# A change to a kernel

A Trainium2 kernel in raw Bass. Each change is traced through the code before it is run; then its result is given, and at the end why.

## The inputs

The reference program's inputs, by name, type and shape:

~~~text
x: float32 [8, 256, 128]
cond_1024: float32 [8, 128]
mask_BxS_ik0: int32 [8, 256]
L0_cond_norm_w: float32 [128]
L0_cond_scale_w: float32 [128, 128]
L0_cond_scale_b: float32 [128]
L0_cond_shift_w: float32 [128, 128]
L0_cond_shift_b: float32 [128]
L0_cond_qkv_w: float32 [384, 128]
L0_cond_proj_w: float32 [128, 128]
L0_cond_proj_b: float32 [128]
L0_cond_mlp_w1: float32 [1024, 128]
L0_cond_mlp_b1: float32 [1024]
L0_cond_mlp_w2: float32 [128, 512]
L0_cond_mlp_b2: float32 [128]
~~~

## The kernel

This version passes the check below. Parts that the changes do not touch are left out, as marked.

~~~python
from contextlib import ExitStack
import concourse.bass as bass
from concourse import mybir
F32 = mybir.dt.float32
F32R = mybir.dt.float32r
BF16 = mybir.dt.bfloat16
I32 = mybir.dt.int32
U32 = mybir.dt.uint32
ALU = mybir.AluOpType
ACT = mybir.ActivationFunctionType
AX = mybir.AxisListType
C = 128
B, N = 8, 256
TOK = B * N
H, D = 16, 8
MLP = 4 * C
G = H // 2
CH = 512
NC = TOK // CH
BC = CH // N
KT = N // 128
WARM = (8, 6)
VW = D + 1
V_AT = 16
V_WINDOW = V_AT + VW
EPS = 1e-6
MASKED = -float(2 ** 100)
ONES_BF16 = 0x3F803F80
Q_PARTS = [0, 0, 0, 1, 1, 2]
K_PARTS = [0, 1, 2, 0, 1, 0]
SLOTS = len(Q_PARTS)
PITCH = 8
HEAD_ROWS = D * PITCH
ROW_MASK = 55
ROW_MAX = 62
STACK_DMAS = 2 * SLOTS + BC
FIRST_DMAS = SLOTS + 1
STACKS = 3
HALVES = 2 * B
UNITS = B * G
PIECES = [(0, 1), (1, 1), (2, 2), (4, 2), (6, 2)]
NP = len(PIECES)
PART_BUFFERS = [0, 0, 1, 2, 0]
MEAN_BANKS = [3, 4, 3, 4, 7]
QK_BANKS = [(5, 6), (7, 4), (5, 6), (5, 6), (7, 6)]
V_BANKS = [6, 7, 7, 5]
TINY = float(2 ** -63)
PRE_Q = (-1, -1, 1, 4, 8)
PRE_K = (-1, -1, 2, 6, 8)
PRE_V = (-1, 3, 5, 7)
PRE_NORM = (-1, -1, -1, 0, 2)
PRE_REST_Q = (-1, -1, 2, 5, 8)
PRE_REST_K = (-1, -1, 3, 7, 9)
MT = MLP // C
LEAD = 8
P_LN_SUM, P_INVERSE_SUM, P_OVER_SUM, P_PROJECT, P_SQUARE, P_MEAN, P_LN_NORM, P_INVERSE_NORM, P_NORM, P_SHIFT, \
    P_SECOND_PART = (7, 8, 9, 11, 12, 15, 15, 16, 18, 20, 23)
RING = 3
RING_TURNS = 2
LAG = 2
AT_INVERSE_SUM, AT_OVER_SUM, AT_PROJECT, AT_RESIDUAL, AT_SQUARE, AT_MEAN, AT_GUARD, AT_INVERSE_NORM, AT_NORM, \
    AT_SHIFT, AT_SECOND_PART = (3, 3, 5, 5, 6, 7, 7, 8, 8, 9, 9)
OUT_LAG = 3
EARLY = NC - 2
K_OVER_SUM, K_SQUARE, K_PARTS_H2 = (3, 4, 6)
W_STEPS = (4, 5, 6, 7, 9, 10)
P_PROJECT_LATE, P_MEAN_LATE, P_LN_LATE = (10, 12, 13)
SPLIT_PAIRS = NC * MLP // C - 2
GB = OUT_LAG + 1
V_NORM, V_SCALE_B, V_SHIFT_B, V_PROJ_B, V_B2, V_B1 = 0, 1, 2, 3, 4, 5
NVEC = V_B1 + 2 * MLP // C
def turn_position(k):
    return 4 * k + 4
def project_position(c):
    return BC * G * (c + 1) + LEAD + (P_PROJECT if c < EARLY else P_PROJECT_LATE)
def square_position(c):
    return BC * G * (c + 1) + LEAD + (P_MEAN if c < EARLY else P_MEAN_LATE)
def ring_items():
    items = []
    for p in range(UNITS + LEAD):
        if p < UNITS:
            items += [("scores", p, 0), ("scores", p, 1)]
        items += [("turn", k) for k in range(RING_TURNS) if turn_position(k) == p]
        items += [("project", c) for c in range(NC - 1) if project_position(c) == p]
        items += [("square", c) for c in range(EARLY, NC - 1) if square_position(c) == p]
    return items
ITEMS = ring_items()
SLOTS_MLP = list(range(AT_PROJECT + 1)) + ["project"] + list(range(AT_PROJECT + 1, AT_MEAN + 1)) + ["square"] + \
    list(range(AT_MEAN + 1, NC * MT))
def piece_columns(e):
    first, count = PIECES[e]
    return first // BC, slice(first % BC * N, (first % BC + count) * N)
def batches_until(e):
    return PIECES[e][0] + PIECES[e][1]
def piece_of(b):
    return b if b < BC else b // BC + 1
def item(*what):
    return ITEMS.index(what)
def drained(n):
    return n + 1
def turn_bank(k):
    return 6 + k // 2 % 2
def square_bank(c):
    return 6 + (BC * (c + 1)) % 2
def build(nc, x_t, small, mask, front_w, back_w, out_t):
    o_rows = nc.dram_tensor("o_rows", [B, 2, 4, 32, N], F32).ap()
    ctx = ExitStack()
    with ctx:
        def sb(name, shape, dt=F32):
            return ctx.enter_context(nc.sbuf_tensor(name, shape, dt))
        def sem(name):
            return ctx.enter_context(nc.semaphore(name))
# ... lines 113 to 117 left out
        scale_w, shift_w, qkv_w = front[:, 0:C], front[:, C:2 * C], front[:, 2 * C:5 * C]
        back = sb("back", [C, C + 3 * MLP])
        proj_w, w_mlp = back[:, 0:C], back[:, C:C + 3 * MLP]
        mean_w = sb("mean_w", [C, C])
        ones = sb("ones", [B, C])
# ... lines 123 to 157 left out
        xn2 = o_den
        out_sb = o_num
        sig_x1, gated = h, rs
        silu = xn
        h2_hi = sb("h2_hi", [C, G // 2, CH], F32R)
        h2_lo = sb("h2_lo", [C, G // 2, CH], F32R)
        w_parts = sb("w_parts", [C, 6, CH], F32R)
        with ExitStack() as stacks:
            k_stack = stacks.enter_context(nc.sbuf_tensor("k_stack", [C, STACKS, G, CH], BF16))
            q_stack = stacks.enter_context(nc.sbuf_tensor("q_stack", [C, STACKS, G, CH], BF16))
        gated_hi = sb("gated_hi", [C, G // 2, CH], F32R)
        gated_lo = sb("gated_lo", [C, G // 2, CH], F32R)
        bank = ctx.enter_context(nc.psum_tensor("bank", [C, 8, CH], F32))
        s_in = sem("s_in")
# ... lines 172 to 238 left out
        s_gated_hi = sem("s_gated_hi")
        s_gated_lo = sem("s_gated_lo")
        s_w2 = sem("s_w2")
        s_out = sem("s_out")
        s_store = sem("s_store")
        def words_of(rows):
            return rows.bitcast(F32).rearrange("p (s t) -> p s t", t=CH)
        block = ctx.enter_context(nc.Block())
        @block.sync
        def _(sp):
            def load_x(e):
                t = slice(PIECES[e][0] * N, batches_until(e) * N)
                sp.dma_start(x_sb[:, t], x_t[:, t]).then_inc(s_x[e], 16)
            load_x(0)
# ... lines 253 to 259 left out
            def ones_rows(i):
                sp.wait_ge(s_fill_q[i], 1)
                sp.dma_start(q_stack[ROW_MASK:C:HEAD_ROWS, i, :, :],
                             ones_row[:, :].unsqueeze(1).to_broadcast([1, 2 * G, CH])).then_inc(s_ones[i], 16)
            def mask_rows(b):
                c, at = b // BC, b % BC * N
                sp.dma_start(k_stack[ROW_MASK:C:HEAD_ROWS, c % STACKS, :, at:at + N],
                             mask_add[b:b + 1, :].unsqueeze(1).to_broadcast([1, 2 * G, N])).then_inc(s_stack[piece_of(b)], 16)
            def part_rows(e, j, stack, side, slots):
                c, at = piece_columns(e)
                for slot in range(SLOTS):
                    if slots[slot] == j:
                        sp.dma_start(stack[slot:C:PITCH, c % STACKS, :, at],
                                     parts[:, PART_BUFFERS[e], side, j, at]).then_inc(s_stack[e], 16)
            def first_stacks(b):
                for j in range(3):
                    sp.wait_ge((s_part0, s_split, s_last)[j][0], b + 1)
                    part_rows(b, j, q_stack, 0, Q_PARTS)
            def stacks_of(e, j):
                if j == 0:
                    c = PIECES[e][0] // BC
                    if c >= STACKS:
                        sp.wait_ge(s_b, 2 * BC * G * (c - STACKS + 1))
                    else:
                        ones_rows(c)
                        sp.wait_ge(s_fill_k[c], 1)
# ... lines 286 to 291 left out
            def store_outputs(b):
                sp.wait_ge(s_od, b + 1)
                sp.dma_start(o_rows[b].rearrange("q j r t -> (j r) q t"),
                             o_sb[:, b % 2, :].rearrange("r (q t) -> r q t", q=2)).then_inc(s_ow[b % 2], 16)
            def load_outputs(b):
                sp.wait_ge(s_ow[b % 2], 16 * (b // 2 + 1))
                c, at = divmod(b, BC)
                rows = o_rows[b].rearrange("q j (s r) t -> (q j s) r t", s=2)
                sp.dma_start(o_den[:, c, at * N:(at + 1) * N],
                             rows[:, D:D + 1, :].to_broadcast([H, D, N])).then_inc(
                                 s_or[c] if c < NC - 1 else s_last_den[at], 16)
                sp.dma_start(o_num[:, c, at * N:(at + 1) * N], rows[:, 0:D, :]).then_inc(s_or[c], 16)
            sp.wait_ge(s_const, 7)
# ... lines 305 to 322 left out
            for b in range(B):
                c, at = b // BC, (b % BC) * N
                sp.wait_ge(s_out, b + 1)
                sp.dma_start(out_t[:, b * N:(b + 1) * N], out_sb[:, c, at:at + N]).then_inc(s_store, 16)
            sp.wait_ge(s_store, 16 * B)
        @block.gpsimd
        def _(pool):
# ... lines 330 to 342 left out
            def second_part(e, i):
                c, at = piece_columns(e)
                pool.wait_ge(s_rest[i], e + 1)
                nc.gpsimd.tensor_copy(parts[:, PART_BUFFERS[e], i, 1, at], rest[:, c % 2, i, at]).then_inc(s_split[i], 1)
            def third_part(e, i):
                c, at = piece_columns(e)
                pool.wait_ge(s_split[i], e + 1)
                nc.gpsimd.tensor_tensor(parts[:, PART_BUFFERS[e], i, 2, at], rest[:, c % 2, i, at],
                                        parts[:, PART_BUFFERS[e], i, 1, at], ALU.subtract).then_inc(s_last[i], 1)
            def later_parts(e):
                for i in range(2):
                    second_part(e, i)
                for i in range(2):
                    third_part(e, i)
            def over_sum(c):
                pool.wait_ge(s_rec, 2 * c + 2)
                nc.gpsimd.tensor_tensor(o_num[:, c, :], o_num[:, c, :], o_den[:, c, :], ALU.mult).then_inc(s_on, 1)
            def square_2(c):
                pool.wait_ge(s_ad, drained(item("project", c)))
                if c >= 1:
                    pool.wait_ge(s_squares, c)
                nc.gpsimd.tensor_tensor(sq2_early, y[:, c, :], y[:, c, :], ALU.mult).then_inc(s_sq2_early, 1)
                pool.wait_ge(s_sq2_early, c + 1)
                nc.gpsimd.tensor_copy(h2_hi[:, c, :], sq2_early).then_inc(s_sq2_hi, 1)
                pool.wait_ge(s_sq2_hi, c + 1)
                nc.gpsimd.tensor_tensor(h2_lo[:, c, :], sq2_early, h2_hi[:, c, :].bitcast(F32),
                                        ALU.subtract).then_inc(s_sq2_lo, 1)
            def parts_h2(c):
                pool.wait_ge(s_h2_whole, BC * (c + 1))
                nc.gpsimd.tensor_copy(h2_hi[:, c, :], h2[:, c, :]).then_inc(s_h2_early, 1)
                pool.wait_ge(s_h2_early, c + 1)
                nc.gpsimd.tensor_tensor(h2_lo[:, c, :], h2[:, c, :], h2_hi[:, c, :].bitcast(F32),
                                        ALU.subtract).then_inc(s_h2_lo_early, 1)
            def w_part(n):
                i, second = divmod(n, 2)
                w = w_mlp[:, i * CH:(i + 1) * CH]
                if n == 0:
                    pool.wait_ge(s_wb, 16)
                if second:
                    pool.wait_ge(s_w_parts, 2 * i + 1)
                    nc.gpsimd.tensor_tensor(w_parts[:, 3 + i, :], w, w_parts[:, i, :].bitcast(F32),
                                            ALU.subtract).then_inc(s_w_parts, 1)
                else:
                    nc.gpsimd.tensor_copy(w_parts[:, i, :], w).then_inc(s_w_parts, 1)
            def first_k_stack(b, j):
                pool.wait_ge((s_part0, s_split, s_last)[j][1], b + 1)
                for slot in range(SLOTS):
                    if K_PARTS[slot] == j:
                        pool.dma_start(k_stack[slot:C:PITCH, 0, :, b * N:(b + 1) * N],
                                       parts[:, 0, 1, j, b * N:(b + 1) * N]).then_inc(s_first_k[b], 16)
# ... lines 393 to 402 left out
            for k in range(HALVES):
                pool.wait_ge(s_ad, drained(item("scores", 4 * k + 3, 1)))
                if k >= 2:
                    pool.wait_ge(*((s_a, item("turn", k - 2) + 1) if k - 2 < RING_TURNS else
                                   (s_turn, k - 2 - RING_TURNS + 1)))
                neg = neg_max[:, k % 2, :, :, :]
# ... lines 409 to 415 left out
                if k in W_STEPS:
                    w_part(W_STEPS.index(k))
                pool.wait_ge(*((s_ad, drained(item("turn", k))) if k < RING_TURNS else (s_turned, k - RING_TURNS + 1)))
                c, at = divmod(k // 2, BC)
                q0 = 4 * (k % 2)
# ... lines 421 to 432 left out
                for c in range(EARLY):
                    if k == 4 * (c + 1) + K_OVER_SUM:
                        over_sum(c)
                    if k == 4 * (c + 1) + K_PARTS_H2:
                        parts_h2(c)
            for n in range(SPLIT_PAIRS):
                pool.wait_ge(s_gated_hi, n + 1)
                if n >= GB:
                    pool.wait_ge(s_w2, n - GB + 1)
                nc.gpsimd.tensor_tensor(gated_lo[:, n % GB, :], gated[:, n % GB, :], gated_hi[:, n % GB, :].bitcast(F32),
                                        ALU.subtract).then_inc(s_gated_lo, 1)
        @block.tensor
        def _(pe):
            def scale_and_shift():
                pe.wait_ge(s_wa, 16)
                pe.wait_ge(s_cond, 3)
                nc.tensor.matmul(bank[:, 0, 0:B], scale_w, cond[:, :], start=True, stop=True)
                nc.tensor.matmul(bank[:, 0, B:2 * B], shift_w, cond[:, :], start=True, stop=True).then_inc(s_small, 1)
            def flags_by_channel():
                pe.wait_ge(s_const, 6)
                pe.wait_ge(s_mask, 3)
                nc.tensor.matmul(bank[:, 1, 0:B], ones[:, :], any_diag[:, :], start=True, stop=True).then_inc(s_small, 1)
            def keep_clock(n):
                for _ in range(n):
                    nc.tensor.matmul(bank[:, 7, 0:C], mean_w[:, :], mean_w[:, :], start=True, stop=True)
            def mean_square(e):
                c, at = piece_columns(e)
                pe.wait_ge(s_sq, e + 1)
                if e == 2:
                    pe.wait_ge(s_inv, 1)
                if e == 3:
                    pe.wait_ge(s_rest[1], 2)
                if e == 4:
                    pe.wait_ge(s_rest[0], 2)
                nc.tensor.matmul(bank[:, MEAN_BANKS[e], at], mean_w[:, :], sq[:, e % 3, at],
                                 start=True, stop=True).then_inc(s_ss, 1)
            def query(e):
                c, at = piece_columns(e)
                pe.wait_ge(s_h, batches_until(e))
                if e == 2:
                    pe.wait_ge(s_rest[0], 1)
                if e == 3:
                    pe.wait_ge(s_rest[0], 3)
                if e == 4:
                    pe.wait_ge(s_v_out, 3)
                nc.tensor.matmul(bank[:, QK_BANKS[e][0], at], qkv_w[:, 0:C], h[:, c % 2, at],
                                 start=True, stop=True).then_inc(s_qk, 1)
            def key(e):
                c, at = piece_columns(e)
                if e == 1:
                    pe.wait_ge(s_inv, 3)
                if e == 2:
                    pe.wait_ge(s_v_out, 1)
                if e >= 3:
                    pe.wait_ge(s_rest[1], e)
                nc.tensor.matmul(bank[:, QK_BANKS[e][1], at], qkv_w[:, C:2 * C], h[:, c % 2, at],
                                 start=True, stop=True).then_inc(s_qk, 1)
            def values(c):
# ... lines 491 to 499 left out
                for t in range(0, CH, C):
                    mm = nc.tensor.matmul(bank[:, V_BANKS[c], t:t + C], h[:, c % 2, t:t + C],
                                          qkv_w[:, 2 * C:3 * C], start=True, stop=True)
                mm.then_inc(s_v, 1)
            def ring_bank(n):
                if n >= RING:
                    pe.wait_ge(s_ad, drained(n - RING))
                return bank[:, n % RING, :]
            def query_scores(u):
                b, g = divmod(u, G)
                c, at = b // BC, (b % BC) * N
                if u % G == 0 and (b < BC or b % BC == 0):
                    e = piece_of(b)
                    pe.wait_ge(s_stack[e], 16 * (FIRST_DMAS if b < BC else STACK_DMAS))
                    if b < BC:
                        pe.wait_ge(s_first_k[b], 16 * SLOTS)
                    if b % BC == 0 and c < STACKS:
                        pe.wait_ge(s_ones[c], 16)
                    if b == 0:
                        pe.wait_ge(s_any, 1)
                scores = [ring_bank(item("scores", u, r)) for r in range(2)]
                for t in range(KT):
                    for r in range(2):
                        rows = slice(r * HEAD_ROWS, r * HEAD_ROWS + ROW_MAX)
                        mm = nc.tensor.matmul(scores[r][:, t * N:(t + 1) * N],
                                              q_stack[rows, c % STACKS, g, at + t * 128:at + (t + 1) * 128],
                                              k_stack[rows, c % STACKS, g, at:at + N], start=True, stop=True,
                                              tile_position=(r * HEAD_ROWS, 0))
                        if t == KT - 1:
                            mm.then_inc(s_a, 1)
            def turn_maxima(k):
                if k < RING_TURNS:
                    turned, done = ring_bank(item("turn", k)), s_a
                else:
                    turned, done = bank[:, turn_bank(k), :], s_turn
                    if k % 2 == 0 and k >= 4:
                        pe.wait_ge(s_od, k // 2 - 1)
                    if k % 2:
# ... lines 538 to 542 left out
                for t in range(KT):
                    mm = nc.tensor.transpose(turned[0:2 * G, t * 64:(t + 1) * 64].bitcast(BF16),
                                             max_parts[:, k % 2, t, :, :, :].rearrange("p r j g -> p (r j g)"),
                                             ident[:, :])
                mm.then_inc(done, 1)
            def project(c):
                projected = ring_bank(item("project", c))
                if c == 0:
                    pe.wait_ge(s_wb, 16)
                pe.wait_ge(s_on, c + 1)
                nc.tensor.matmul(projected, proj_w, o_num[:, c, :], start=True, stop=True).then_inc(s_a, 1)
            def mean_square_2(c):
                if c < EARLY:
                    squares, done = bank[:, square_bank(c), :], s_squares
                    pe.wait_ge(s_turned, 4 * (c + 1) + 4 - RING_TURNS + 1)
                else:
                    squares, done = ring_bank(item("square", c)), s_a
                if c < EARLY:
                    pe.wait_ge(s_sq2_hi, c + 1)
                    nc.tensor.matmul(squares, mean_w[:, :].bitcast(F32R), h2_hi[:, c, :], start=True, stop=False)
                    pe.wait_ge(s_sq2_lo, c + 1)
                    nc.tensor.matmul(squares, mean_w[:, :].bitcast(F32R), h2_lo[:, c, :], start=False, stop=True).then_inc(done, 1)
                    return
                pe.wait_ge(s_sq2, c - EARLY + 1)
                nc.tensor.matmul(squares, mean_w[:, :], sq2[:, c % 2, :], start=True, stop=True).then_inc(done, 1)
            def zero_outputs():
                pe.wait_ge(s_const, 8)
                for i in range(2):
                    pe.wait_ge(s_rest[i], NP)
                for i in range(2):
                    nc.tensor.matmul(bank[:, 6 + i, :], zero_row[:, :], ones_row[:, :], start=True, stop=True)
            def key_scores(u):
                b, g = divmod(u, G)
                c, at = b // BC, (b % BC) * N
                v = 2 * u
                if u % 4 == 0:
                    k = u // 4
                    pe.wait_ge(s_mr[k % 2], 32 * (k // 2 + 1))
                if u == 0:
                    pe.wait_ge(s_inv, 2 * NP)
                if u == 1:
                    pe.wait_ge(s_v_out, NC)
                if v + 1 >= RING:
                    pe.wait_ge(s_e, v + 1 - RING + 1)
                for t in range(KT):
                    for r in range(2):
                        rows = slice(r * HEAD_ROWS, (r + 1) * HEAD_ROWS)
                        mm = nc.tensor.matmul(bank[:, RING + (v + r) % RING, t * N:(t + 1) * N],
                                              k_stack[rows, c % STACKS, g, at + t * 128:at + (t + 1) * 128],
                                              q_stack[rows, c % STACKS, g, at:at + N], start=True, stop=True,
                                              tile_position=(r * HEAD_ROWS, 0))
                        if t == KT - 1:
                            mm.then_inc(s_b, 1)
            def p_times_v(q, t):
                b, quad = divmod(q, 4)
                side, half = divmod(quad, 2)
                if t == 0:
                    pe.wait_ge(s_e, 4 * q + 4)
                    if q == 0:
                        pe.wait_ge(s_const, 9)
                    if quad == 0 and b % BC == 0:
                        pe.wait_ge(s_zeros, b // BC + 1)
                    if quad == 0 and b >= 1:
                        pe.wait_ge(s_turned, 2 * b + 1 - RING_TURNS + 1)
                for j in range(4):
                    first = (4 * quad + j) * V_WINDOW - side * V_AT
                    mm = nc.tensor.matmul(bank[32 * j:32 * j + V_WINDOW, 6 + b % 2, half * N:(half + 1) * N],
                                          v_all[:, b, t, :, :].rearrange("p h w -> p (h w)")[:, first:first + V_WINDOW],
                                          p_exp[:, (2 * q + j // 2) % 4, j % 2, t, :],
                                          start=(quad == 0 and t == 0), stop=(quad == 3 and t == KT - 1),
                                          tile_position=(0, 32 * j))
                if t == KT - 1:
                    mm.then_inc(s_pv, 1)
            def slot_banks(what):
                j = SLOTS_MLP.index(what)
                if j >= 3:
                    before = SLOTS_MLP[j - 3]
                    if before == "project":
                        pe.wait_ge(s_y3, 1)
                    elif before == "square":
                        pe.wait_ge(s_rs3, 1)
                    else:
                        pe.wait_ge(s_gated, before + 1)
                return [bank[:, 2 * (j % 3) + i, :] for i in range(2)]
            def project_last():
                out = slot_banks("project")[0]
                pe.wait_ge(s_on, NC)
                nc.tensor.matmul(out, proj_w, o_num[:, NC - 1, :], start=True, stop=True).then_inc(s_proj, 1)
            def mean_square_last():
                out = slot_banks("square")[0]
                pe.wait_ge(s_sq2, NC - EARLY)
                nc.tensor.matmul(out, mean_w[:, :], sq2[:, (NC - 1) % 2, :], start=True, stop=True).then_inc(s_ss2, 1)
            def mlp_in(n):
                c, m = divmod(n, MT)
                if m == 0:
                    if c < EARLY:
                        pe.wait_ge(s_h2_early, c + 1)
                        pe.wait_ge(s_h2_lo_early, c + 1)
                    else:
                        pe.wait_ge(s_h2, BC * (c - EARLY + 1))
                        pe.wait_ge(s_h2_lo, BC * (c - EARLY + 1))
                if n == 0:
                    pe.wait_ge(s_w_parts, 6)
                    pe.wait_ge(s_ad, drained(len(ITEMS) - 1))
                if n == 1:
                    pe.wait_ge(s_e, 2 * UNITS)
                for i, out in enumerate(slot_banks(n)):
                    w_hi, w_lo = (w_parts[:, 3 * j + i, m * C:(m + 1) * C] for j in range(2))
                    nc.tensor.matmul(out, w_hi, h2_hi[:, c, :], start=True, stop=False)
                    nc.tensor.matmul(out, w_hi, h2_lo[:, c, :], start=False, stop=False)
                    nc.tensor.matmul(out, w_lo, h2_hi[:, c, :], start=False, stop=True).then_inc(s_w1, 1)
            def mlp_out(n):
                c, m = divmod(n, MT)
                pe.wait_ge(*((s_gated_hi, n + 1) if n < SPLIT_PAIRS else (s_gated, n + 1)))
                if n == 0:
                    pe.wait_ge(s_od, B)
                if m == 0 and c >= 2:
                    pe.wait_ge(s_out, BC * (c - 1))
                out = bank[:, 6 + c % 2, :]
                if n >= SPLIT_PAIRS:
                    nc.tensor.matmul(out, w_mlp[:, 2 * MLP + m * C:2 * MLP + (m + 1) * C], gated[:, n % GB, :],
                                     start=False, stop=(m == MT - 1)).then_inc(s_w2, 1)
                    return
                w_hi, w_lo = (w_parts[:, 3 * j + 2, m * C:(m + 1) * C] for j in range(2))
                nc.tensor.matmul(out, w_hi, gated_hi[:, n % GB, :], start=(m == 0), stop=False)
                nc.tensor.matmul(out, w_lo, gated_hi[:, n % GB, :], start=False, stop=False)
                pe.wait_ge(s_gated_lo, n + 1)
                nc.tensor.matmul(out, w_hi, gated_lo[:, n % GB, :], start=False, stop=(m == MT - 1)).then_inc(s_w2, 1)
            pe.wait_ge(s_const, 1)
            keep_clock(WARM[0])
            mean_square(0)
            scale_and_shift()
            flags_by_channel()
            mean_square(1)
            keep_clock(WARM[1])
            query(0)
            key(0)
            query(1)
            key(1)
            mean_square(2)
            values(0)
            mean_square(3)
            mean_square(4)
            for p in range(UNITS + LEAD):
                u = p - LEAD
                if p < UNITS:
                    query_scores(p)
                if u >= 0:
                    key_scores(u)
                for e in range(2, NP):
                    if p == PRE_Q[e]:
                        query(e)
                    if p == PRE_K[e]:
                        key(e)
                    if p == PRE_V[e - 1]:
                        values(e - 1)
                if u == LAG:
                    zero_outputs()
                if u >= LAG:
                    p_times_v((u - LAG) // 2, (u - LAG) % 2)
                if p % 4 == 0 and 4 <= p <= UNITS:
                    turn_maxima(p // 4 - 1)
                for c in range(NC - 1):
                    if p == project_position(c):
                        project(c)
                    if p == square_position(c):
                        mean_square_2(c)
            mlp_in(0)
            for u in range(UNITS - LAG, UNITS):
                p_times_v(u // 2, u % 2)
            for n in range(NC * MT + OUT_LAG):
                if 1 <= n < NC * MT:
                    mlp_in(n)
                if n >= OUT_LAG:
                    mlp_out(n - OUT_LAG)
                if n == AT_PROJECT:
                    project_last()
                if n == AT_MEAN:
                    mean_square_last()
        @block.scalar
        def _(act):
            nc.scalar.preload_act_table_set("natural_log_exp_and_others")
            def square(e):
                c, at = piece_columns(e)
                act.wait_ge(s_x[e], 16)
                if e >= 3:
                    act.wait_ge(s_ss, e - 2)
                t = slice(PIECES[e][0] * N, batches_until(e) * N)
                nc.scalar.activation(sq[:, e % 3, at], x_sb[:, t], ACT.Square).then_inc(s_sq, 1)
            def logarithm(t, s):
                nc.scalar.activation(t, t, ACT.Ln).then_inc(s, 1)
            def power_of_logarithm(t, exponent, s, n):
                act.wait_ge(s, n)
                nc.scalar.activation(t, t, ACT.Exp, scale=exponent).then_inc(s, 1)
            def inverse_norm(e):
                c, at = piece_columns(e)
                act.wait_ge(s_ss, e + 1)
                nc.scalar.activation(rs[:, c, at], bank[:, MEAN_BANKS[e], at], ACT.Ln, bias=words[:, 2:3]).then_inc(s_inv, 1)
                power_of_logarithm(rs[:, c, at], -0.5, s_inv, 2 * e + 1)
            def shifted(e):
                c, at = piece_columns(e)
                act.wait_ge(s_xn, e + 1)
                if c >= 2:
                    act.wait_ge(s_v, c - 1)
                for b in range(PIECES[e][0], batches_until(e)):
                    t = slice(b % BC * N, (b % BC + 1) * N)
                    nc.scalar.activation(h[:, c % 2, t], xn[:, c % 2, t], ACT.Identity,
                                         bias=shift[:, b:b + 1], scale=gain[:, b:b + 1]).then_inc(s_h, 1)
            def first_part_q(e):
                c, at = piece_columns(e)
                if e == NP - 1:
                    for i in range(BC):
                        act.wait_ge(s_stack[i], 16 * FIRST_DMAS)
                        act.wait_ge(s_first_k[i], 16 * SLOTS)
                act.wait_ge(s_qk, 2 * e + 1)
                nc.scalar.activation(parts[:, PART_BUFFERS[e], 0, 0, at], bank[:, QK_BANKS[e][0], at],
                                     ACT.Copy).then_inc(s_part0[0], 1)
            def first_part_k(e):
                act.wait_ge(s_qk, 2 * e + 2)
                if e == 0:
                    act.wait_ge(s_any, 1)
                for b in range(PIECES[e][0], batches_until(e)):
                    t = slice(b % BC * N, (b % BC + 1) * N)
                    nc.scalar.activation(parts[:, PART_BUFFERS[e], 1, 0, t], bank[:, QK_BANKS[e][1], t],
                                         ACT.Copy, scale=any_all[:, b:b + 1]).then_inc(s_part0[1], 1)
            def values(c):
                act.wait_ge(s_v, c + 1)
                nc.scalar.activation(v_all[:, BC * c:BC * (c + 1), :, :, 0:D],
                                     bank[:, V_BANKS[c], :].rearrange("p (b t h d) -> p b t h d", b=BC, t=KT, h=H),
                                     ACT.Copy).then_inc(s_v_out, 1)
            def fill_q(c):
                act.wait_ge(s_words, 2)
                nc.scalar.activation(words_of(q_stack[:, c, :, :].rearrange("p g t -> p (g t)")),
                                     words[:, 1:2].unsqueeze(2).to_broadcast([C, 4, CH]), ACT.Copy).then_inc(s_fill_q[c], 1)
            def fill_k(c):
                act.wait_ge(s_words, 1)
                nc.scalar.activation(words_of(k_stack[:, c, :, :].rearrange("p g t -> p (g t)")),
                                     words[:, 0:1].unsqueeze(2).to_broadcast([C, 4, CH]), ACT.Copy).then_inc(s_fill_k[c], 1)
# ... lines 781 to 817 left out
            def drain_output(b):
                act.wait_ge(s_pv, 4 * b + 4)
                if b >= 2:
                    act.wait_ge(s_ow[b % 2], 16 * (b // 2))
                nc.scalar.activation(o_sb[:, b % 2, :], bank[:, 6 + b % 2, :], ACT.Copy).then_inc(s_od, 1)
            def turned(k):
                act.wait_ge(s_turn, k - RING_TURNS + 1)
                act.wait_ge(s_mr[k % 2], 32 * (k // 2))
                nc.scalar.activation(max_rows[:, k % 2, :], bank[0:2 * G, turn_bank(k), 0:2 * 64].bitcast(BF16),
                                     ACT.Copy).then_inc(s_turned, 1)
            def ln_sum(c):
                act.wait_ge(s_or[c], 32 * BC)
                logarithm(o_den[:, c, :], s_rec)
            def inverse_sum(c):
                power_of_logarithm(o_den[:, c, :], -1.0, s_rec, 2 * c + 1)
            def square_2(c):
                act.wait_ge(s_y3, 1)
                act.wait_ge(s_squares, c - 2 + 1)
                nc.scalar.activation(sq2[:, c % 2, :], y[:, c, :], ACT.Square).then_inc(s_sq2, 1)
            def ln_norm_2(c):
                if c < EARLY:
                    act.wait_ge(s_squares, c + 1)
                    nc.scalar.activation(rs2[:, c, :], bank[:, square_bank(c), :], ACT.Ln,
                                         bias=words[:, 2:3]).then_inc(s_inv2, 1)
                    return
                act.wait_ge(*((s_ad, drained(item("square", c))) if c < NC - 1 else (s_rs3, 1)))
                logarithm(rs2[:, c, :], s_inv2)
            def inverse_norm_2(c):
                power_of_logarithm(rs2[:, c, :], -0.5, s_inv2, 2 * c + 1)
            def shifted_2(c):
                for b in range(BC * c, BC * c + BC):
                    at = (b % BC) * N
                    act.wait_ge(s_xn2, EARLY + b - BC * EARLY + 1)
                    nc.scalar.activation(h2_hi[:, c, at:at + N], xn2[:, c, at:at + N], ACT.Identity,
                                         bias=shift[:, b:b + 1]).then_inc(s_h2, 1)
            def shifted_whole(c):
                if c == 0:
                    act.wait_ge(s_stack[NP - 1], 16 * STACK_DMAS)
                act.wait_ge(s_xn2, c + 1)
                for i in range(BC):
                    b = BC * c + i
                    at = slice(i * N, (i + 1) * N)
                    nc.scalar.activation(h2[:, c, at], xn2[:, c, at], ACT.Identity,
                                         bias=shift[:, b:b + 1], scale=gain[:, b:b + 1]).then_inc(s_h2_whole, 1)
            for u in range(UNITS):
# ... lines 863 to 870 left out
                for k in range(RING_TURNS, HALVES):
                    if u == turn_position(k) - LEAD:
                        turned(k)
                if u % G == LAG and G < u < G * (B - 1):
                    drain_output(u // G - 1)
                for c in range(NC - 1):
                    behind = u - BC * G * (c + 1)
                    if c >= EARLY and behind == P_LN_LATE:
                        ln_norm_2(c)
                    if c >= EARLY and behind == P_LN_LATE + 1:
                        inverse_norm_2(c)
                    if behind == P_LN_SUM:
                        ln_sum(c)
                    if behind == P_INVERSE_SUM:
                        inverse_sum(c)
                    if c < NC - 2 and behind == P_LN_NORM:
                        ln_norm_2(c)
                    if c < NC - 2 and behind == P_INVERSE_NORM:
                        inverse_norm_2(c)
                    if c < NC - 2 and behind == P_SHIFT:
                        shifted_whole(c)
            def first_part_gated(n):
                act.wait_ge(s_gated, n + 1)
                if n >= GB:
                    act.wait_ge(s_w2, n - GB + 1)
                nc.scalar.activation(gated_hi[:, n % GB, :], gated[:, n % GB, :], ACT.Copy).then_inc(s_gated_hi, 1)
            for n in range(NC * MT):
                m = n % MT
                act.wait_ge(s_w1, 2 * n + 1)
                if n >= 2:
                    act.wait_ge(s_silu, n - 1)
                nc.scalar.activation(sig_x1[:, n % 2, :], bank[:, 2 * (SLOTS_MLP.index(n) % 3), :], ACT.Sigmoid,
                                     bias=vec[:, V_B1 + m:V_B1 + m + 1]).then_inc(s_sig_x1, 1)
                if 1 <= n <= SPLIT_PAIRS:
                    first_part_gated(n - 1)
                if n == AT_INVERSE_SUM + 1:
# ... lines 907 to 916 left out
        def _(dve):
# ... lines 918 to 934 left out
            def flags():
                dve.wait_ge(s_in_mask, 16)
                nc.vector.tensor_scalar(valid[:, :], mask_sb[:, :], 0.0, None, ALU.not_equal).then_inc(s_mask, 1)
                dve.wait_ge(s_mask, 1)
                nc.vector.tensor_reduce(out=any_valid[:, :], in_=valid[:, :], axis=AX.X, op=ALU.max).then_inc(s_mask, 1)
                dve.wait_ge(s_mask, 2)
                dve.wait_ge(s_const, 5)
                nc.vector.tensor_scalar(any_diag[:, :], eye8[:, :], any_valid[:, :], None, ALU.mult).then_inc(s_mask, 1)
            def gains():
                dve.wait_ge(s_small, 1)
                nc.vector.tensor_scalar(gain[:, :], bank[:, 0, 0:B], vec[:, V_SCALE_B:V_SCALE_B + 1], 1.0,
                                        ALU.add, ALU.add).then_inc(s_gain, 1)
                nc.vector.tensor_scalar(shift[:, :], bank[:, 0, B:2 * B], vec[:, V_SHIFT_B:V_SHIFT_B + 1], None,
                                        ALU.add).then_inc(s_shift, 1)
                dve.wait_ge(s_gain, 1)
                nc.vector.tensor_scalar(gain[:, :], gain[:, :], 0.1, 10.0, ALU.max, ALU.min).then_inc(s_gain, 1)
                dve.wait_ge(s_gain, 2)
                nc.vector.tensor_scalar(gain[:, :], gain[:, :], vec[:, V_NORM:V_NORM + 1], None,
                                        ALU.mult).then_inc(s_gain, 1)
            def added_to_masked():
                nc.vector.tensor_scalar(valid[:, :], valid[:, :], 1.0, -MASKED, ALU.subtract, ALU.mult).then_inc(s_mask, 1)
                dve.wait_ge(s_mask, 4)
                nc.vector.tensor_scalar(mask_add[:, :], valid[:, :], any_valid[:, :], None, ALU.mult).then_inc(s_mask, 1)
            def norm(e):
                c, at = piece_columns(e)
                dve.wait_ge(s_inv, 2 * e + 2)
                if c >= 2:
                    dve.wait_ge(s_h, batches_until(e) - 2 * BC)
                t = slice(PIECES[e][0] * N, batches_until(e) * N)
                nc.vector.scalar_tensor_tensor(out=xn[:, c % 2, at], in0=rs[:, c, at], scalar=1 / EPS, in1=x_sb[:, t],
                                               op0=ALU.min, op1=ALU.mult).then_inc(s_xn, 1)
            def rest_of_q(e):
                c, at = piece_columns(e)
                if c >= 2:
                    dve.wait_ge(s_last[0], e - 1)
                dve.wait_ge(s_part0[0], e + 1)
                nc.vector.tensor_tensor(rest[:, c % 2, 0, at], bank[:, QK_BANKS[e][0], at],
                                        parts[:, PART_BUFFERS[e], 0, 0, at], ALU.subtract).then_inc(s_rest[0], 1)
            def rest_of_k(e):
                c, at = piece_columns(e)
                if c >= 2:
                    dve.wait_ge(s_last[1], e - 1)
                dve.wait_ge(s_part0[1], batches_until(e))
                for b in range(PIECES[e][0], batches_until(e)):
                    t = slice(b % BC * N, (b % BC + 1) * N)
                    done = nc.vector.scalar_tensor_tensor(out=rest[:, c % 2, 1, t], in0=bank[:, QK_BANKS[e][1], t],
                                                          scalar=any_all[:, b:b + 1],
                                                          in1=parts[:, PART_BUFFERS[e], 1, 0, t],
                                                          op0=ALU.mult, op1=ALU.subtract)
                    if b == batches_until(e) - 1:
                        done.then_inc(s_rest[1], 1)
            def second_part(e, i):
                c, at = piece_columns(e)
                dve.wait_ge(s_rest[i], e + 1)
                nc.vector.tensor_copy(parts[:, 0, i, 1, at], rest[:, 0, i, at]).then_inc(s_split[i], 1)
            def third_part(e, i):
                c, at = piece_columns(e)
                dve.wait_ge(s_split[i], e + 1)
                nc.vector.tensor_tensor(parts[:, 0, i, 2, at], rest[:, 0, i, at], parts[:, 0, i, 1, at],
                                        ALU.subtract).then_inc(s_last[i], 1)
            def maxima(u):
                k, g = divmod(u, 4)
                if g == 0 and k >= 2:
                    dve.wait_ge(s_mp, 2 * (k - 1))
                for par in range(2):
                    n = item("scores", u, par)
                    dve.wait_ge(s_a, n + 1)
                    nc.vector.tensor_reduce(out=neg_max[:, k % 2, :, par, g],
                                            in_=bank[:, n % RING, :].rearrange("p (t k) -> p t k", t=KT),
                                            axis=AX.X, op=ALU.max, negate=True).then_inc(s_ad, 1)
            def turned(k):
                dve.wait_ge(s_a, item("turn", k) + 1)
                nc.vector.tensor_copy(max_rows[:, k % 2, :],
                                      bank[0:2 * G, item("turn", k) % RING, 0:2 * 64].bitcast(BF16)).then_inc(s_ad, 1)
            def drain_output(b):
                dve.wait_ge(s_pv, 4 * b + 4)
                dve.wait_ge(s_od, b)
                dve.wait_ge(s_ow[b % 2], 16 * (b // 2))
                nc.vector.tensor_copy(o_sb[:, b % 2, :], bank[:, 6 + b % 2, :]).then_inc(s_od, 1)
            def last_reciprocal(i):
                dve.wait_ge(s_last_den[i], 16)
                at = slice(i * N, (i + 1) * N)
                nc.vector.reciprocal(o_den[:, NC - 1, at], o_den[:, NC - 1, at]).then_inc(s_rec, 1)
            def over_sum(c):
                dve.wait_ge(s_rec, 2 * c + 2)
                if c == NC - 1:
                    dve.wait_ge(s_or[c], 16 * BC)
                nc.vector.tensor_tensor(o_num[:, c, :], o_num[:, c, :], o_den[:, c, :], ALU.mult).then_inc(s_on, 1)
            def residual(c, at, done):
                nc.vector.scalar_tensor_tensor(out=y[:, c, :], in0=bank[:, at, :],
                                               scalar=vec[:, V_PROJ_B:V_PROJ_B + 1],
                                               in1=x_sb[:, c * CH:(c + 1) * CH], op0=ALU.add,
                                               op1=ALU.add).then_inc(done, 1)
            def guard_2(c, at, done):
                nc.vector.tensor_scalar(rs2[:, c, :], bank[:, at, :], EPS * EPS, None, ALU.max).then_inc(done, 1)
            def norm_whole(c):
                dve.wait_ge(s_inv2, 2 * c + 2)
                nc.vector.scalar_tensor_tensor(out=xn2[:, c, :], in0=rs2[:, c, :], scalar=1 / EPS, in1=y[:, c, :],
                                               op0=ALU.min, op1=ALU.mult).then_inc(s_xn2, 1)
            def norm_2(c):
                dve.wait_ge(s_inv2, 2 * c + 2)
                for i in range(BC):
                    b = BC * c + i
                    nc.vector.scalar_tensor_tensor(out=xn2[:, c, i * N:(i + 1) * N],
                                                   in0=y[:, c, i * N:(i + 1) * N], scalar=gain[:, b:b + 1],
                                                   in1=rs2[:, c, i * N:(i + 1) * N],
                                                   op0=ALU.mult, op1=ALU.mult).then_inc(s_xn2, 1)
            def second_part_h2(c):
                for i in range(BC):
                    b = BC * c + i
                    at = slice(i * N, (i + 1) * N)
                    dve.wait_ge(s_h2, b - BC * EARLY + 1)
                    nc.vector.scalar_tensor_tensor(out=h2_lo[:, c, at], in0=xn2[:, c, at], scalar=shift[:, b:b + 1],
                                                   in1=h2_hi[:, c, at].bitcast(F32), op0=ALU.add,
                                                   op1=ALU.subtract).then_inc(s_h2_lo, 1)
            def add_out(c):
                dve.wait_ge(s_w2, MT * (c + 1))
                for at in range(0, CH, N):
                    nc.vector.scalar_tensor_tensor(out=out_sb[:, c, at:at + N], in0=bank[:, 6 + c % 2, at:at + N],
                                                   scalar=vec[:, V_B2:V_B2 + 1], in1=y[:, c, at:at + N],
                                                   op0=ALU.add, op1=ALU.add).then_inc(s_out, 1)
            flags()
            gains()
            norm(0)
            dve.wait_ge(s_small, 2)
            nc.vector.tensor_copy(any_all[:, :], bank[:, 1, 0:B]).then_inc(s_any, 1)
            norm(1)
            added_to_masked()
            rest_of_q(0)
            second_part(0, 0)
            rest_of_k(0)
            second_part(0, 1)
            for i in range(2):
                third_part(0, i)
            rest_of_q(1)
            second_part(1, 0)
            rest_of_k(1)
            second_part(1, 1)
            norm(2)
            for p in range(UNITS + LEAD):
                if p < UNITS:
                    maxima(p)
                for k in range(RING_TURNS):
                    if p == turn_position(k):
                        turned(k)
                for e in range(2, NP):
                    if p == PRE_NORM[e]:
                        norm(e)
                    if p == PRE_REST_Q[e]:
                        rest_of_q(e)
                    if p == PRE_REST_K[e]:
                        rest_of_k(e)
                if p == G * (B - 1) + LAG + LEAD:
                    drain_output(B - 2)
                for c in range(NC - 1):
                    behind = p - LEAD - BC * G * (c + 1)
                    if c >= EARLY and behind == P_OVER_SUM:
                        over_sum(c)
                    if p == project_position(c):
                        n = item("project", c)
                        dve.wait_ge(s_a, n + 1)
                        residual(c, n % RING, s_ad)
                    if c == NC - 2 and p == project_position(c) + 1:
                        dve.wait_ge(s_ad, drained(item("project", c)))
                        dve.wait_ge(s_squares, EARLY)
                        nc.vector.tensor_tensor(sq2[:, c % 2, :], y[:, c, :], y[:, c, :], ALU.mult).then_inc(s_sq2, 1)
                    if c >= EARLY and p == square_position(c):
                        n = item("square", c)
                        dve.wait_ge(s_a, n + 1)
                        guard_2(c, n % RING, s_ad)
                    if c < EARLY and behind == P_NORM:
                        norm_whole(c)
            last_reciprocal(0)
            norm_2(NC - 2)
            drain_output(B - 1)
            for n in range(NC * MT):
                c, m = divmod(n, MT)
                first = 2 * (SLOTS_MLP.index(n) % 3)
                dve.wait_ge(s_sig_x1, n + 1)
                nc.vector.scalar_tensor_tensor(out=silu[:, n % 2, :], in0=bank[:, first, :],
                                               scalar=vec[:, V_B1 + m:V_B1 + m + 1], in1=sig_x1[:, n % 2, :],
                                               op0=ALU.add, op1=ALU.mult).then_inc(s_silu, 1)
                dve.wait_ge(s_silu, n + 1)
                dve.wait_ge(s_w1, 2 * n + 2)
                if n >= GB:
                    dve.wait_ge(s_gated_lo, n - GB + 1)
                b1 = vec[:, V_B1 + MT + m:V_B1 + MT + m + 1]
                nc.vector.scalar_tensor_tensor(out=gated[:, n % GB, :], in0=bank[:, first + 1, :], scalar=b1,
                                               in1=silu[:, n % 2, :], op0=ALU.add, op1=ALU.mult).then_inc(s_gated, 1)
                if n == AT_INVERSE_SUM + 2:
                    second_part_h2(NC - 2)
                if n == AT_OVER_SUM:
                    last_reciprocal(1)
                    over_sum(NC - 1)
                if n == AT_RESIDUAL:
                    dve.wait_ge(s_proj, 1)
                    residual(NC - 1, 2 * (SLOTS_MLP.index("project") % 3), s_y3)
                if n == AT_GUARD:
                    dve.wait_ge(s_ss2, 1)
# ... lines 1134 to 1136 left out
                if n == AT_SECOND_PART:
                    second_part_h2(NC - 1)
                if m == OUT_LAG and c >= 1:
                    add_out(c - 1)
            add_out(NC - 1)
def kernel(x, cond_1024, mask_BxS_ik0, L0_cond_norm_w, L0_cond_scale_w, L0_cond_scale_b, L0_cond_shift_w,
# ... lines 1143 to 1147 left out
    def turned(a):
        return np.ascontiguousarray(np.asarray(a).T)
    by_output = [(m % 2) * C // 2 + (m // 2) * D + d for m in range(H) for d in range(D)]
    by_row = [(2 * g + r) * D + d for r in range(2) for d in range(D) for g in range(G)]
    qkv_w = np.asarray(L0_cond_qkv_w)
    vectors = [np.asarray(v).reshape(-1, C) for v in
               (L0_cond_norm_w, L0_cond_scale_b, L0_cond_shift_b, L0_cond_proj_b, L0_cond_mlp_b2, L0_cond_mlp_b1,
                cond_1024)]
    w2 = np.asarray(L0_cond_mlp_w2).T.reshape(MT, C, C).transpose(1, 0, 2).reshape(C, MLP)
    arrays = {
        "x_t": turned(np.asarray(x).reshape(TOK, C)),
# ... lines 1159 to 1163 left out
    }
    nc = bacc.Bacc("TRN2", target_bir_lowering=False, num_devices=1)
    args = [nc.dram_tensor(name, a.shape, mybir.dt.from_np(a.dtype), kind="ExternalInput").ap()
            for name, a in arrays.items()]
    out_t = nc.dram_tensor("out_t", (C, TOK), F32, kind="ExternalOutput").ap()
    build(nc, *args, out_t)
    result = run_bass_kernel_spmd(nc, [arrays], core_ids=[0]).results[0]["out_t"]
    return np.ascontiguousarray(result.T).reshape(B, N, C)
~~~

## The check

Each version is built for the chip and then run in the instruction-level simulator with its race detector on. The run must end, and the outputs must be finite and agree with the reference within bounds. A version can fail by a data race, a semaphore race, a deadlock, NaN or inf, wrong values, a read of memory that it has not written, or a refusal by the build. The simulator fills memory that was never written with NaN and refuses most reads of bytes that still belong to an earlier tile. The race detector takes semaphore waits and drains, with what follows from them, as order. Queue order serves between TensorE's matmuls and transposes, except in the row-tile case below; on another engine it does not order a compute instruction's write after an earlier compute instruction's read, whatever the distance. It also counts as data races, when nothing orders them, two engines on one PSUM bank and 32-partition quadrant, reads included; two matmuls from different row tiles of one tiling mode into one bank and quadrant; and two Pool instructions in which different Q7 cores both read or both write the same 16 partitions, the cores being counted from each operand's start partition. A wait on an engine's compute instruction covers its earlier compute instructions. Most reads of SBUF or PSUM bytes last written under another tensor's name are refused, padding included.

## Change 1, to the kernel above

~~~diff
--- before.py
+++ after.py
@@ -651,18 +651,34 @@
                     nc.tensor.matmul(out, w_hi, h2_hi[:, c, :], start=True, stop=False)
                     nc.tensor.matmul(out, w_hi, h2_lo[:, c, :], start=False, stop=False)
                     nc.tensor.matmul(out, w_lo, h2_hi[:, c, :], start=False, stop=True).then_inc(s_w1, 1)
+            def last_out(n):
+                m = n % MT
+                for i in range(BC):
+                    at = slice(i * N, (i + 1) * N)
+                    out = bank[:, 7 - i, at]
+                    if n >= SPLIT_PAIRS:
+                        mm = nc.tensor.matmul(out, w_mlp[:, 2 * MLP + m * C:2 * MLP + (m + 1) * C],
+                                              gated[:, n % GB, at], start=False, stop=(m == MT - 1))
+                    else:
+                        w_hi, w_lo = (w_parts[:, 3 * j + 2, m * C:(m + 1) * C] for j in range(2))
+                        nc.tensor.matmul(out, w_hi, gated_hi[:, n % GB, at], start=(m == 0), stop=False)
+                        nc.tensor.matmul(out, w_lo, gated_hi[:, n % GB, at], start=False, stop=False)
+                        if i == 0:
+                            pe.wait_ge(s_gated_lo, n + 1)
+                        mm = nc.tensor.matmul(out, w_hi, gated_lo[:, n % GB, at], start=False, stop=False)
+                    if i == 1 or m == MT - 1:
+                        mm.then_inc(s_w2, 1)
             def mlp_out(n):
                 c, m = divmod(n, MT)
                 pe.wait_ge(*((s_gated_hi, n + 1) if n < SPLIT_PAIRS else (s_gated, n + 1)))
                 if n == 0:
                     pe.wait_ge(s_od, B)
                 if m == 0 and c >= 2:
-                    pe.wait_ge(s_out, BC * (c - 1))
+                    pe.wait_ge(s_out, BC * (c - 1 if c < NC - 1 else c))
+                if c == NC - 1:
+                    last_out(n)
+                    return
                 out = bank[:, 6 + c % 2, :]
-                if n >= SPLIT_PAIRS:
-                    nc.tensor.matmul(out, w_mlp[:, 2 * MLP + m * C:2 * MLP + (m + 1) * C], gated[:, n % GB, :],
-                                     start=False, stop=(m == MT - 1)).then_inc(s_w2, 1)
-                    return
                 w_hi, w_lo = (w_parts[:, 3 * j + 2, m * C:(m + 1) * C] for j in range(2))
                 nc.tensor.matmul(out, w_hi, gated_hi[:, n % GB, :], start=(m == 0), stop=False)
                 nc.tensor.matmul(out, w_lo, gated_hi[:, n % GB, :], start=False, stop=False)
@@ -1048,9 +1064,11 @@
                                                    in1=h2_hi[:, c, at].bitcast(F32), op0=ALU.add,
                                                    op1=ALU.subtract).then_inc(s_h2_lo, 1)
             def add_out(c):
-                dve.wait_ge(s_w2, MT * (c + 1))
                 for at in range(0, CH, N):
-                    nc.vector.scalar_tensor_tensor(out=out_sb[:, c, at:at + N], in0=bank[:, 6 + c % 2, at:at + N],
+                    last = c == NC - 1 and at > 0
+                    dve.wait_ge(s_w2, MT * (c + 1) + (1 if last else 0))
+                    nc.vector.scalar_tensor_tensor(out=out_sb[:, c, at:at + N],
+                                                   in0=bank[:, 6 if last else 6 + c % 2, at:at + N],
                                                    scalar=vec[:, V_B2:V_B2 + 1], in1=y[:, c, at:at + N],
                                                    op0=ALU.add, op1=ALU.add).then_inc(s_out, 1)
             flags()
~~~

### Trace

1. Hunks, in the diff's order.
- Hunk 1a adds `last_out(n)` on TensorE. It splits each output matmul into two column halves, in banks 7 and 6. It reads `gated`, `gated_hi`, `gated_lo`, `w_parts` and `w_mlp`, waits on `s_gated_lo` and increments `s_w2`.
- Hunk 1b changes `mlp_out`: the `s_out` wait becomes `BC * (c - 1 if c < NC - 1 else c)`, chunk `NC - 1` goes to `last_out`, and the `n >= SPLIT_PAIRS` branch is removed.
- Hunk 2 changes `add_out(c)` on VectorE: a wait on `s_w2` per half, and bank 6 for the second half of the last chunk.

2. Constants. `TOK` = 2048, `NC` = 4, `BC` = 2, `N` = 256, `CH` = 512, `MT` = 4. `NC * MT` = 16, `SPLIT_PAIRS` = 14, `OUT_LAG` = 3 and `GB` = 4. Chunk 3 is n = 12 to 15: 12 and 13 are split, 14 and 15 are plain. The removed branch served only n >= 14, and all such n now enter `last_out`. For c <= 2, n is at most 11, so the remaining split body is the right one.

3. Values of the new `s_out` wait. For c = 2, n = 8, it is 2 * 1 = 2, as before. For c = 3, n = 12, it is 2 * 3 = 6, where it was 4. `add_out(0)`, `add_out(1)` and `add_out(2)` each add 2. They are issued at DVE n = 7, 11 and 15, by `if m == OUT_LAG and c >= 1`. So 6 is reached only when `add_out(2)` has finished.

4. Does TensorE block at n = 12 on something VectorE cannot reach? In the PE loop, turn n = 15 issues `mlp_in(15)` first and then `mlp_out(12)`. The slots wait of `mlp_in(15)` is on `SLOTS_MLP[j - 3]` = 12, that is `s_gated` >= 13, and `gated` 12 needs `s_w1` >= 26 from `mlp_in(12)`, issued earlier. The wait for 6 therefore begins with all 32 increments of `s_w1` issued.

5. VectorE from there, turn n = 15. It needs `s_sig_x1` >= 16, `s_w1` >= 32 and `s_gated_lo` >= 12. The sigmoid of n = 15 needs `s_w1` >= 31 and `s_silu` >= 14. ScalarE's preceding `first_part_gated(13)`, at its n = 14, needs `s_gated` >= 14 and `s_w2` >= 13 - 4 + 1 = 10. Pool's n = 11 needs `s_gated_hi` >= 12 and `s_w2` >= 8. TensorE has issued `mlp_out(11)` in turn 14, so `s_w2` gets to 12. All are met. Then `add_out(2)` waits for `s_w2` >= 12, which holds, and `s_out` reaches 6. The cycle does not close: nothing before `add_out(2)` asks for 13. The left-out lines 907 to 916 and 1134 to 1136 cannot be read; 1134 to 1136 follow `if n == AT_GUARD`, at n = 7, long before this point.

6. Counts of `s_w2` in chunk 3, from `if i == 1 or m == MT - 1`. n = 12 has m = 0: only i = 1 increments, giving 13. n = 13 gives 14. n = 14 gives 15. n = 15 has m = 3: i = 0 gives 16, i = 1 gives 17. In `add_out(3)` the first half waits for 4 * 4 = 16, the second for 17. Value 16 is the i = 0 matmul of n = 15, the last write to bank 7. Value 17 is the last write to bank 6. All increments come from TensorE matmuls, which the Trainium skill's TensorE page says complete in program order, so neither wait can be met by another increment.

7. Banks. i = 0 writes `bank[:, 7, 0:256]` and i = 1 writes `bank[:, 6, 256:512]`. `add_out(3)` reads `6 + 3 % 2` = 7 at columns 0:256, then 6 at 256:512. Columns and banks agree. While VectorE reads bank 7 after 16, TensorE may still write bank 6. Different banks do not collide, and no TensorE write to bank 7 follows count 16.

8. Could i = 1 of n = 12 overwrite chunk 2's sum in bank 6 before it is read? Chunk 2 uses `6 + c % 2` = 6, read by `add_out(2)`, both halves. The wait for 6 stands before `last_out(12)`, and the second half of `add_out(2)` makes the sixth increment, so both reads are over. Bank 7 held chunk 1, read by `add_out(1)`, which ended at 4. The old value 4 would have left bank 6 open; the printed `else c` closes it.

9. Accumulation bits. At n = 12, i = 0, the first matmul has `start=(m == 0)` true and clears bank 7's bits. At i = 1 the start clears bank 6's. Each half keeps its own bank, so neither start touches the other half's partial sum. This is the hazard named on the Trainium skill's PSUM page, which two open groups in one bank would have met. Later matmuls are start False, so they add: n = 12 gives three products, n = 13 three, n = 14 and 15 one each. `stop` is true only at m = 3, in the plain branch. Since n = 12 and 13 have m = 0 and 1, the constant `stop=False` in the split branch equals the old value.

10. Operands. `w_hi` and `w_lo` come from `w_parts[:, 2, ...]` and `w_parts[:, 5, ...]`, as in the old body; the moving side is 256 F32R columns from `gated_hi` and `gated_lo`. The plain branch pairs F32 `w_mlp` with F32 `gated`, the same types as the removed branch. Output runs are 256 fp32, contiguous, inside one bank. `mm` is set in both branches before `then_inc`.

11. Is `gated_lo` read before it is written? `if i == 0: pe.wait_ge(s_gated_lo, n + 1)` stands before the first read of it. The i = 1 half is later in the same queue, behind that wait. Pool's n = 12 needs `s_gated_hi` >= 13 and `s_w2` >= 9, already reached when TensorE gets there. For n = 13 it needs 14 and 10. Neither depends on `last_out`.

12. Slot reuse. Ring waits on `s_w2` from ScalarE and Pool reach at most 10, all in the range where one increment is one n. The extra increment to 17 is after every one of them. For plain n = 14 and 15, `s_gated` >= n + 1 is waited for in `mlp_out`; `gated` slots 2 and 3 get no later write, as VectorE's loop ends at 15. `gated_hi` slots 0 and 1 are not rewritten after n = 13.

13. Other users of banks 6 and 7. `p_times_v` is closed by `s_od` >= 8 at n = 0. `project_last`, `mean_square_last` and `mlp_in` use `2 * (j % 3) + i`, banks 0 to 5.

14. Stores. `add_out(3)` makes `s_out` 7 and 8, in the order of the halves, and the sync loop waits for b + 1 = 7 and 8 for columns 0:256 and 256:512 of chunk 3. For c < 3 the repeated wait on the same value changes nothing.

15. Weighing. Counts, banks, columns and start flags agree. The riskiest new access is i = 1 of n = 12 writing bank 6 behind chunk 2; `pe.wait_ge(s_out, BC * (c - 1 if c < NC - 1 else c))` closes it at 6, and step 5 shows that wait reachable. The forecast is a pass, with small doubt left for lines not printed.

Verdict before the run: it passes the check (chance of passing: 95 in 100).

### Result

The version passed the check. It also gave the right result on a Trainium2 chip.

## Why change 1 passed

A near version failed with a data race:

~~~text
PsumBankConflict: PSUM bank conflict (core 0): DVE READ(bank) and the earlier PE WRITE(bank) both use PSUM bank 7, partitions 0-31, and nothing orders them: the earlier instruction is PE instruction #1001 and engine DVE is only synchronized with PE instructions through #1000.
Prior Instruction I-1883 :  PE Matmult out=[dt.float32@bank_set+3840:[[4096, 128], [1, 256]]] in=[dt.float32@rs_set+1792:[[2048, 128], [1, 256]], dt.float32@back_set+1536:[[1664, 128], [1, 128]]] start_tensor_calc=False stop_tensor_calc=True tile_size=(128, 128) tile_position=(0, 0)  update:S[s_w2]++1
[cut]
~~~

From that version to this one:

~~~diff
--- before.py
+++ after.py
@@ -652,4 +652,21 @@
                     nc.tensor.matmul(out, w_hi, h2_lo[:, c, :], start=False, stop=False)
                     nc.tensor.matmul(out, w_lo, h2_hi[:, c, :], start=False, stop=True).then_inc(s_w1, 1)
+            def last_out(n):
+                m = n % MT
+                for i in range(BC):
+                    at = slice(i * N, (i + 1) * N)
+                    out = bank[:, 7 - i, at]
+                    if n >= SPLIT_PAIRS:
+                        mm = nc.tensor.matmul(out, w_mlp[:, 2 * MLP + m * C:2 * MLP + (m + 1) * C],
+                                              gated[:, n % GB, at], start=False, stop=(m == MT - 1))
+                    else:
+                        w_hi, w_lo = (w_parts[:, 3 * j + 2, m * C:(m + 1) * C] for j in range(2))
+                        nc.tensor.matmul(out, w_hi, gated_hi[:, n % GB, at], start=(m == 0), stop=False)
+                        nc.tensor.matmul(out, w_lo, gated_hi[:, n % GB, at], start=False, stop=False)
+                        if i == 0:
+                            pe.wait_ge(s_gated_lo, n + 1)
+                        mm = nc.tensor.matmul(out, w_hi, gated_lo[:, n % GB, at], start=False, stop=False)
+                    if i == 1 or m == MT - 1:
+                        mm.then_inc(s_w2, 1)
             def mlp_out(n):
                 c, m = divmod(n, MT)
@@ -658,15 +675,9 @@
                     pe.wait_ge(s_od, B)
                 if m == 0 and c >= 2:
-                    pe.wait_ge(s_out, BC * (c - 1))
+                    pe.wait_ge(s_out, BC * (c - 1 if c < NC - 1 else c))
+                if c == NC - 1:
+                    last_out(n)
+                    return
                 out = bank[:, 6 + c % 2, :]
-                if n == NC * MT - 1:
-                    for at in range(0, CH, N):
-                        nc.tensor.matmul(out[:, at:at + N], w_mlp[:, 2 * MLP + m * C:2 * MLP + (m + 1) * C],
-                                         gated[:, n % GB, at:at + N], start=False, stop=(at > 0)).then_inc(s_w2, 1)
-                    return
-                if n >= SPLIT_PAIRS:
-                    nc.tensor.matmul(out, w_mlp[:, 2 * MLP + m * C:2 * MLP + (m + 1) * C], gated[:, n % GB, :],
-                                     start=False, stop=False).then_inc(s_w2, 1)
-                    return
                 w_hi, w_lo = (w_parts[:, 3 * j + 2, m * C:(m + 1) * C] for j in range(2))
                 nc.tensor.matmul(out, w_hi, gated_hi[:, n % GB, :], start=(m == 0), stop=False)
@@ -1055,6 +1066,8 @@
             def add_out(c):
                 for at in range(0, CH, N):
-                    dve.wait_ge(s_w2, MT * (c + 1) + (at // N if c == NC - 1 else 0))
-                    nc.vector.scalar_tensor_tensor(out=out_sb[:, c, at:at + N], in0=bank[:, 6 + c % 2, at:at + N],
+                    last = c == NC - 1 and at > 0
+                    dve.wait_ge(s_w2, MT * (c + 1) + (1 if last else 0))
+                    nc.vector.scalar_tensor_tensor(out=out_sb[:, c, at:at + N],
+                                                   in0=bank[:, 6 if last else 6 + c % 2, at:at + N],
                                                    scalar=vec[:, V_B2:V_B2 + 1], in1=y[:, c, at:at + N],
                                                    op0=ALU.add, op1=ALU.add).then_inc(s_out, 1)
~~~

The place most easily broken is the end of chunk 3. After `s_w2` reaches 16, VectorE reads the first half of the sum while TensorE may still be writing the second half. `out = bank[:, 7 - i, at]` puts that write in bank 6, and `in0=bank[:, 6 if last else 6 + c % 2, at:at + N]` reads it there only at 17.

The near version kept both halves of n = 15 in `bank[:, 6 + c % 2, :]`, bank 7. Its message names PE #1001, writing at offset 3840 = 7 * 512 + 256, which is bank 7, columns 256:512. VectorE was ordered only through #1000, the first half, whose increment makes 16. The columns are disjoint, but the bank and partitions are shared. The deciding rule is that of the message, and the Trainium skill's PSUM page agrees: two engines may not access one bank and quadrant at once, whatever the columns. The near version on a chip is not run.

Using bank 6 brings one new duty, since chunk 2's sum lies there. `pe.wait_ge(s_out, BC * (c - 1 if c < NC - 1 else c))` waits for 6, when both reads of `add_out(2)` are done. TensorE has by then issued all that `add_out(2)` needs, `s_w2` of 12 included, so the wait ends.

The trace in hindsight. The forecast was right. Step 7 decided it: first half in bank 7 at 16, second half in bank 6 at 17. Step 8 closed the reuse of bank 6 and steps 4 and 5 the possible cycle. The recount agrees: `SLOTS_MLP[14]` is 12, `s_w2` ends at 17, ring waits on it reach 10, and `add_out(2)` brings `s_out` to 6. Step 5 noted the left-out lines near `AT_GUARD` without resting on them; the pass settles that doubt for the simulator, and the chip run also gave the right result.

To carry over. When an accumulated PSUM tile is split so that one half is read while the other is still being written, check that the halves lie in different banks or different 32-partition quadrants, not just different columns, and that a borrowed bank's previous reader has finished before its first new write.
